# A change to a kernel

A Trainium2 kernel in Tile for eight cores. Each change is traced through the code before it is run; then its result is given, and at the end why.

## The inputs

From the reference program:

~~~python
kernel_name = 'mk_adj_ffn_d1_adj_r2_e0c368'
~~~

The reference program's inputs, by name, type and shape, before any split over the cores:

~~~text
x: bfloat16 [128, 64, 128]
adj: bfloat16 [64, 64]
L0_gnn_W1: bfloat16 [256, 128]
L0_gnn_b1: bfloat16 [256]
L0_gnn_g1: bfloat16 [256]
L0_gnn_be1: bfloat16 [256]
L0_gnn_W2: bfloat16 [128, 256]
L0_gnn_b2: bfloat16 [128]
L0_gnn_g2: bfloat16 [128]
L0_gnn_be2: bfloat16 [128]
L0_ffn_router_w: bfloat16 [8, 128]
L0_ffn_w1: bfloat16 [8, 341, 128]
L0_ffn_w2: bfloat16 [8, 128, 341]
L0_ffn_w3: bfloat16 [8, 341, 128]
~~~

## The kernel

This version passes the check below.

~~~python
import concourse.bass as bass
import concourse.tile as tile
from concourse import mybir
from concourse.libnrt import PhysicalAddress, fabric_of
from concourse.replica_groups import get_dma_mask_from_physical, logical_to_physical_core_id
BF = mybir.dt.bfloat16
F32 = mybir.dt.float32
AF = mybir.ActivationFunctionType
ALU = mybir.AluOpType
AX = mybir.AxisListType
ET = mybir.EngineType
EPS = 1e-5
TOK = 1024
NT = 8
E, H, C = 8, 341, 128
T, Q = 11, 31
NG = 2
KP = 124
NCH = NG * T
HU = 114
CAP = 64
def input_shard_spec():
    return {"x": (("core_a", "core_b", "hbm"), None, None)}
def kernel(tc, ins, outs):
    nc = tc.nc
    with (
        tc.sbuf_pool(name="const", bufs=1) as cp,
        tc.sbuf_pool(name="act", bufs=4) as wp,
        tc.psum_pool(name="ps", bufs=1) as pp,
        tc.manual_schedule(engines={ET.PE, ET.Activation, ET.DVE, ET.Pool, ET.SP}),
    ):
        body(tc, nc, ins, outs[0], cp, wp, pp)
def body(tc, nc, ins, out, cp, wp, pp):
    V, S, G, PE = nc.vector, nc.scalar, nc.gpsimd, nc.tensor
    group = [list(range(8))]
    def sb(shape, dt, name, pool=cp, **kw):
        return pool.tile(shape, dt, name=name, **kw)
    def psum(name, tag, dt):
        return pp.tile([128, 512 if dt is F32 else 1024], dt, name=name, tag=tag, bufs={"g": 6, "w": 1, "d": 1}[tag])
    def psg(name, dt=F32):
        return psum(name, "g", dt)
    def psw(name, dt=F32):
        return psum(name, "w", dt)
    def psd(name, dt=F32):
        return psum(name, "d", dt)
    x_tok = sb([128, NT, C], BF, "x_tok")
    adj = sb([128, 64], BF, "adj")
    xr = ins["x"].rearrange("b n c -> (b n) c").rearrange("(t p) c -> p t c", p=128)
    w1n = sb([128, 2, 128], BF, "w1n")
    w2n = sb([128, 256], BF, "w2n")
    rwn = sb([8, 128], BF, "rwn")
    bn = sb([128, 6], BF, "bn")
    nat = {nm: sb([KP, NG, T * C], BF, nm + "nat") for nm in ("w1", "w3")}
    nat["w2"] = sb([C, E, H], BF, "w2nat")
    for t in (0, 2):
        nc.sync.dma_start(out=x_tok[:, t:t + 2, :], in_=xr[:, t:t + 2, :])
    nc.sync.dma_start(out=w1n[:], in_=ins["L0_gnn_W1"].rearrange("(j p) c -> p j c", p=128))
    for t in (4, 6):
        nc.sync.dma_start(out=x_tok[:, t:t + 2, :], in_=xr[:, t:t + 2, :])
    nc.sync.dma_start(out=w2n[:], in_=ins["L0_gnn_W2"][:, :])
    nc.sync.dma_start(out=rwn[:], in_=ins["L0_ffn_router_w"][:, :])
    for nm in ("w1", "w3"):
        nc.sync.dma_start(
            out=nat[nm][:],
            in_=ins["L0_ffn_" + nm].rearrange("e h c -> (e h c)").rearrange("(g p f) -> p g f", g=NG, p=KP))
    rank = nc.sync.partition_id()
    epsc = sb([128, 1], F32, "epsc")
    V.memset(epsc[:], EPS)
    warm = sb([128, 1], F32, "warm")
    S.activation(warm[:], epsc[:], AF.Sqrt)
    ones_f = sb([128, 128], F32, "ones_f")
    id_f = sb([128, 128], F32, "id_f")
    id2 = sb([64, 2, 64], F32, "id2")
    a64 = sb([64, 2, 64], F32, "a64")
    mhalf = sb([128, 4], F32, "mhalf")
    V.memset(mhalf[:], -0.5)
    G.memset(ones_f[:], 1.0)
    G.affine_select(out=id_f[:], in_=ones_f[:], compare_op=ALU.is_equal, fill=0.0, base=0,
                    pattern=[[-1, 128]], channel_multiplier=1)
    G.dma_start(out=adj[:], in_=ins["adj"][:, :].unsqueeze(0).to_broadcast([2, 64, 64]))
    G.dma_start(out=bn[:, 0:2], in_=ins["L0_gnn_g1"].rearrange("(j p) -> p j", p=128))
    G.dma_start(out=bn[:, 2:4], in_=ins["L0_gnn_be1"].rearrange("(j p) -> p j", p=128))
    jmat = sb([128, 1], BF, "jmat")
    V.memset(jmat[:], 1.0 / C)
    ident = sb([128, 128], BF, "ident")
    V.tensor_copy(ident[:], id_f[:])
    offd = sb([128, 64], BF, "offd")
    for pb in (slice(0, 64), slice(64, 128)):
        V.tensor_scalar(offd[pb, :], id_f[pb, pb], -1.0, 1.0, ALU.mult, ALU.add)
    cmat = sb([128, 128], BF, "cmat")
    V.tensor_scalar(cmat[:], id_f[:], -1.0 / C, None, ALU.add)
    def keep_warm(ps, n):
        for _ in range(n):
            PE.matmul(ps[:, 0:128], lhsT=ident[:], rhs=ident[:], start=True, stop=True)
    idle0 = psw("idle0")
    keep_warm(idle0, 13)
    twice = lambda m: m.unsqueeze(1).to_broadcast([64, 2, 64])
    flat = lambda m: m.rearrange("p a b -> p (a b)")
    V.tensor_copy(id2[:], twice(id_f[0:64, 0:64]))
    dg = psg("dg")
    st = sb([128, NT, 6], F32, "st")
    mv = sb([128, NT, 2], F32, "mv")
    rstd = sb([128, NT], F32, "rstd")
    xTn = sb([128, 2, 512], BF, "xTn")
    w1T = sb([128, 256], BF, "w1T_gnn")
    w1c = sb([128, 256], BF, "w1c")
    w2T = sb([128, 264], BF, "w2T_gnn")
    gs = sb([128, NT, 256], BF, "gs")
    junk = sb([128, 64], F32, "junk")
    rsum = sb([128, 1], F32, "rsum")
    dinv = sb([128, 1], F32, "dinv")
    ahs = sb([64, 3, 64], F32, "ahs")
    V.memset(ahs[:], 0.0)
    ahT = sb([128, 128], BF, "ahT")
    def ln_stats(t):
        V.bn_stats(st[:, t, :], x_tok[:, t, :])
    def ln_aggr(t):
        V.bn_aggr(mv[:, t, :], st[:, t, :])
    def ln_sqrt(hf):
        sl = slice(4 * hf, 4 * hf + 4)
        S.activation(rstd[:, sl], mv[:, sl, 1], AF.Sqrt, bias=epsc[:, 0:1], scale=1.0)
    def ln_rec(hf):
        sl = slice(4 * hf, 4 * hf + 4)
        V.reciprocal(rstd[:, sl], rstd[:, sl])
    xT_ps = [psd("xT_ps0", BF), psg("xT_ps1", BF)]
    def x_trans(ts):
        for t in ts:
            PE.transpose(xT_ps[t // 4][:, t % 4 * 128:(t % 4 + 1) * 128], x_tok[:, t, :], ident[:])
    g_ps = {}
    def lin1(t):
        if t % 2 == 0:
            g_ps[t] = psg(f"g{t}")
        g = g_ps[t // 2 * 2][:, (t % 2) * 256:(t % 2) * 256 + 256]
        g_ps[t, 0] = g
        PE.matmul(g, lhsT=xTn[:, t // 4, (t % 4) * 128:(t % 4 + 1) * 128], rhs=w1c[:], start=True, stop=True)
    def lin1_out(t, eng):
        if eng is S:
            S.activation(gs[:, t, :], g_ps[t, 0], AF.Identity, scale=rstd[:, t:t + 1])
        else:
            eng.tensor_scalar(gs[:, t, :], g_ps[t, 0], rstd[:, t:t + 1], None, ALU.mult)
    x_trans(range(4))
    keep_warm(idle0, 1)
    wt_ps = psg("wt_ps", BF)
    for j in range(2):
        PE.transpose(wt_ps[:, j * 128:(j + 1) * 128], w1n[:, j, :], ident[:])
    keep_warm(idle0, 2)
    x_trans(range(4, 6))
    S.copy(xTn[:, 0, :], xT_ps[0][:, 0:512])
    for t in range(4):
        ln_stats(t)
    G.tensor_tensor(a64[:], twice(adj[0:64, :]), id2[:], ALU.add)
    upto = sb([128, 128], BF, "upto")
    iot = sb([128, CAP, 8], BF, "iot")
    G.affine_select(out=upto[:], in_=ones_f[:], compare_op=ALU.is_ge, fill=0.0, base=0,
                    pattern=[[1, 128]], channel_multiplier=-1)
    G.iota(iot[:], pattern=[[1, CAP], [0, 8]], base=1, channel_multiplier=0, allow_small_or_imprecise_dtypes=True)
    for t in range(4):
        ln_aggr(t)
    ln_sqrt(0)
    V.scalar_tensor_tensor(junk[:], adj[:], 1.0, offd[:], ALU.mult, ALU.mult, accum_out=rsum[:])
    PE.matmul(dg[:, 0:1], lhsT=flat(a64[:]), rhs=ones_f[0:64, 0:1], start=True, stop=True)
    S.copy(w1T[:], wt_ps[:, 0:256])
    S.activation(dinv[:], dg[:, 0:1], AF.Sqrt, bias=rsum[:, 0:1], scale=1.0)
    ln_stats(4)
    ln_rec(0)
    for t in (5, 6):
        ln_stats(t)
    w1c_ps = psg("w1c_ps")
    PE.matmul(w1c_ps[:, 0:256], lhsT=cmat[:], rhs=w1T[:], start=True, stop=True)
    S.copy(w1c[:], w1c_ps[:, 0:256])
    x_trans(range(6, 8))
    keep_warm(psg("idle1"), 2)
    V.reciprocal(dinv[:], dinv[:])
    V.tensor_scalar(ahs[:, 1, :], a64[:, 0, :], dinv[0:64, 0:1], None, ALU.mult)
    ln_stats(7)
    for t in range(4, 8):
        ln_aggr(t)
    for t in range(4):
        lin1(t)
    ahT_ps = psw("ahT_ps")
    for b in range(2):
        PE.matmul(ahT_ps[:, 64 * b:64 * b + 64], lhsT=flat(ahs[:, 1 - b:3 - b, :]), rhs=id_f[0:64, 0:64],
                  start=True, stop=True)
    S.copy(xTn[:, 1, :], xT_ps[1][:, 0:512])
    lin1_out(0, S)
    lin1_out(1, S)
    lin1_out(2, V)
    lin1_out(3, V)
    ln_sqrt(1)
    S.activation(ahT[:], ahT_ps[:, 0:128], AF.Identity, scale=dinv[:, 0:1])
    S.dma_start(out=nat["w2"][:], in_=ins["L0_ffn_w2"].rearrange("e c h -> c e h"))
    ln_rec(1)
    for t in range(4, 8):
        lin1(t)
    for j in range(2):
        PE.transpose(wt_ps[:, 256 + j * 128:256 + (j + 1) * 128], w2n[:, j * 128:(j + 1) * 128], ident[:])
    PE.transpose(wt_ps[:, 512:520], rwn[:], ident[0:8, 0:8])
    for t in range(4, 8):
        lin1_out(t, V if t == 6 else S)
    S.copy(w2T[:], wt_ps[:, 256:520])
    h_ps = [[None, None], [None, None]]
    st1 = sb([128, 2, 2, 6], F32, "st1")
    for nh in range(2):
        for j in range(2):
            p = psg(f"h{j}{nh}")
            for t in range(4):
                PE.matmul(p[:, t * 128:(t + 1) * 128], lhsT=gs[:, 4 * nh + t, j * 128:(j + 1) * 128], rhs=ahT[:],
                          start=True, stop=True)
            V.bn_stats(st1[:, j, nh, :], p[:])
            h_ps[j][nh] = p
    G.dma_start(out=bn[:, 4:5], in_=ins["L0_gnn_g2"].rearrange("(j p) -> p j", p=128))
    G.dma_start(out=bn[:, 5:6], in_=ins["L0_gnn_be2"].rearrange("(j p) -> p j", p=128))
    xT = sb([128, 2, 512], BF, "xT")
    def reorder(eng, dst, src, **kw):
        d = dst.rearrange("c (a b p) -> c a p b", a=2, b=2)
        s = src.rearrange("c (a p b) -> c a p b", a=2, b=2)
        if kw:
            eng.activation(d, s, AF.Identity, **kw)
        else:
            eng.copy(d, s)
    wT = {nm: sb([128, E, 3 * HU], BF, nm + "T") for nm in ("w1", "w3")}
    w2p = sb([C, E, 3 * HU], BF, "w2p")
    w2x = sb([HU, 3 * E, C], BF, "w2x")
    for m in (wT["w1"], wT["w3"], w2p):
        G.memset(m[:, :, H:], 0.0)
    def wtrans(nm, j0):
        ps = {0: psg, 16: psd, 8: psw}[j0](f"tp{nm}{j0}", BF)
        n = min(8, NCH - j0)
        for i in range(n):
            g, t = divmod(j0 + i, T)
            PE.transpose(ps[:, i * KP:(i + 1) * KP], nat[nm][:, g, t * C:(t + 1) * C], ident[0:KP, 0:KP])
        def evac(eng):
            for g in range(NG):
                a, b = max(j0, g * T), min(j0 + n, g * T + T)
                if a < b:
                    d = wT[nm][:, 4 * g:4 * g + 4, (a - g * T) * Q:(b - g * T) * Q]
                    (S.copy if eng is S else V.tensor_copy)(
                        d.rearrange("c e (t q) -> c t e q", q=Q),
                        ps[:, (a - j0) * KP:(b - j0) * KP].rearrange("c (t e q) -> c t e q", e=4, q=Q))
        return evac
    def w2_perm(e0, e1):
        G.tensor_copy(w2p[:, e0:e1, 0:H].rearrange("c e (t q) -> c e t q", q=Q),
                      nat["w2"][:, e0:e1, :].rearrange("c e (q t) -> c e t q", t=T))
    def w2_trans(b, ps, a=0, z=8):
        for i in range(a, z):
            e, k = divmod(8 * b + i, 3)
            PE.transpose(ps[0:HU, i * C:(i + 1) * C], w2p[:, e, k * HU:(k + 1) * HU], ident[:])
        def evac(eng, a=0, z=8):
            (S.copy if eng is S else V.tensor_copy)(
                w2x[:, 8 * b + a:8 * b + z, :].rearrange("p a b -> p (a b)"), ps[0:HU, a * C:z * C])
        return evac
    def exchange(src, n, name):
        rcv = sb([128, 8, n], F32, name)
        with tc.collective(replica_groups=group, shared_outs=[rcv[:]], sems=1, stream=name) as cc:
            inc = cc.remote_dma_broadcast_einops(rcv[:], src, remote_sem=cc.sems[0], repeat="R p f -> S p R f")
            cc.wait_inc(cc.sems[0], inc, acquire=[rcv[:]])
        return rcv
    G.tensor_copy(xT[:, 0, :].rearrange("c (a b p) -> c a p b", a=2, b=2),
                  xTn[:, 0, :].rearrange("c (a p b) -> c a p b", a=2, b=2))
    reorder(S, xT[:, 1, :], xTn[:, 1, :])
    rwc_ps = psw("rwc_ps")
    PE.matmul(rwc_ps[:, 0:8], lhsT=cmat[:], rhs=w2T[:, 256:264], start=True, stop=True)
    rwf = sb([128, 16], F32, "rwf")
    rwb = sb([128, 2, 16], BF, "rwb")
    S.copy(rwf[:, 0:8], rwc_ps[:, 0:8])
    r1 = exchange(st1[:].rearrange("p a b c -> p (a b c)"), 24, "bn1")
    G.tensor_copy(rwf[:, 8:16:2], rwf[:, 1:8:2])
    G.tensor_copy(rwf[:, 9:16:2], rwf[:, 0:8:2])
    wtrans("w1", 0)(S)
    ev = wtrans("w1", 16)
    ev1 = wtrans("w1", 8)
    ev1(S)
    ev(V)
    ev3 = [wtrans("w3", 0), wtrans("w3", 16), wtrans("w3", 8)]
    keep_warm(psg("idle3"), 8)
    bnf = sb([128, 6], F32, "bnf")
    V.tensor_copy(bnf[:], bn[:])
    V.tensor_copy(rwb[:, 0, :], rwf[:])
    V.tensor_tensor(rwb[:, 1, :], rwf[:], rwb[:, 0, :], ALU.subtract)
    cmg = sb([128, 128], F32, "cmg")
    rwg = sb([128, 16], F32, "rwg")
    G.tensor_scalar(cmg[:], cmat[:], bnf[:, 4:5], 1.0, ALU.mult, ALU.mult)
    G.tensor_scalar(rwg[:], rwf[:], bnf[:, 4:5], 1.0, ALU.mult, ALU.mult)
    w2_perm(0, 1)
    mv1 = sb([128, 2, 2], F32, "mv1")
    sd1 = sb([128, 2], F32, "sd1")
    rs1 = sb([128, 2], F32, "rs1")
    gm1 = sb([128, 2], F32, "gm1")
    bi1 = sb([128, 2], F32, "bi1")
    nbe1 = sb([128, 1], F32, "nbe1")
    V.tensor_scalar(nbe1[:], bnf[:, 3:4], -1.0, None, ALU.mult)
    for j in range(2):
        V.bn_aggr(mv1[:, j, :], r1[:, :, 12 * j:12 * j + 12])
    S.activation(sd1[:], mv1[:, :, 1], AF.Sqrt, bias=epsc[:, 0:1], scale=1.0)
    V.tensor_tensor(gm1[:], mv1[:, :, 0], bnf[:, 0:2], ALU.mult)
    V.scalar_tensor_tensor(bi1[:, 0:1], sd1[:, 0:1], bnf[:, 2:3], gm1[:, 0:1], ALU.mult, ALU.subtract)
    V.scalar_tensor_tensor(bi1[:, 1:2], sd1[:, 1:2], nbe1[:, 0:1], gm1[:, 1:2], ALU.mult, ALU.add)
    V.reciprocal(rs1[:], sd1[:])
    w2s = sb([128, 2, 128], BF, "w2s")
    for j in range(2):
        G.tensor_scalar(w2s[:, j, :], w2T[:, j * 128:(j + 1) * 128], rs1[:, j:j + 1], 1.0, ALU.mult, ALU.mult)
    w2_perm(1, 3)
    u = sb([128, 2, TOK], BF, "u")
    for nh in range(2):
        sl = slice(nh * 512, (nh + 1) * 512)
        S.activation(u[:, 0, sl], h_ps[0][nh][:], AF.Relu, bias=bi1[:, 0:1], scale=bnf[:, 0:1])
        V.tensor_scalar(u[:, 1, sl], h_ps[1][nh][:], bnf[:, 1:2], bi1[:, 1:2], ALU.mult, ALU.max)
    def reorder_v(dst, src):
        V.tensor_scalar(dst.rearrange("c (a b p) -> c a p b", a=2, b=2),
                        src.rearrange("c (a p b) -> c a p b", a=2, b=2), nml[:, 0:1], None, ALU.add)
    ob = sb([128, 2, 512], BF, "ob")
    st2 = sb([128, 2, 6], F32, "st2")
    mvl = sb([128, 2], F32, "mvl")
    nml = sb([128, 1], F32, "nml")
    o_ps = []
    for nh in range(2):
        p = psg(f"o{nh}")
        for j in range(2):
            PE.matmul(p[:], lhsT=w2s[:, j, :],
                      rhs=u[:, j, nh * 512:(nh + 1) * 512], start=(j == 0), stop=(j == 1))
        if nh == 0:
            ev3[1](V)
        V.bn_stats(st2[:, nh, :], p[:])
        o_ps.append(p)
    r2 = exchange(st2[:].rearrange("p a b -> p (a b)"), 12, "bn2")
    ev3[2](S)
    ev3[0](S)
    ev2 = [w2_trans(0, psg("tpw20", BF))]
    ev2[0](S, 0, 4)
    xm = [psg("xm0"), psw("xm1")]
    tile_of = lambda m, t: m[:, t // 4, (t % 4) * 128:(t % 4 + 1) * 128]
    def centred(hf, src, w, start):
        for i in range(4):
            PE.matmul(xm[hf][:, i * 128:(i + 1) * 128], lhsT=tile_of(src, 4 * hf + i), rhs=w,
                      start=start and i == 0, stop=False, skip_group_check=True)
    def logits(src, w, start):
        for i in range(8):
            for k in range(2):
                PE.matmul(lg[:, i * 8:(i + 1) * 8], lhsT=tile_of(src, i), rhs=w[:, k, i % 2 * 8:i % 2 * 8 + 8],
                          start=start and i == 0 and k == 0, stop=False, skip_group_check=True)
    for hf in range(2):
        centred(hf, xT, cmat[:], True)
    lg = psd("lg")
    logits(xT, rwb, True)
    idle2 = psg("idle2")
    keep_warm(idle2, 22)
    V.bn_aggr(mvl[:], st2[:].rearrange("p a b -> p (a b)"))
    V.tensor_scalar(nml[:], mvl[:, 0:1], -1.0, None, ALU.mult)
    reorder(S, ob[:, 0, :], o_ps[0][:], bias=nml[:, 0:1], scale=1.0)
    reorder_v(ob[:, 1, :], o_ps[1][:])
    w2_perm(3, 5)
    mv2 = sb([128, 2], F32, "mv2")
    sd2 = sb([128, 1], F32, "sd2")
    rs2 = sb([128, 1], F32, "rs2")
    s2 = sb([128, 1], F32, "s2")
    dmg = sb([128, 1], F32, "dmg")
    t2 = sb([128, 1], F32, "t2")
    t2b = sb([128, 1], BF, "t2b")
    cms = sb([128, 128], BF, "cms")
    rsf = sb([128, 16], F32, "rsf")
    rsb = sb([128, 2, 16], BF, "rsb")
    V.bn_aggr(mv2[:], r2[:].rearrange("p a b -> p (a b)"))
    ev2[0](S, 4, 8)
    S.activation(sd2[:], mv2[:, 1:2], AF.Sqrt, bias=epsc[:, 0:1], scale=1.0)
    zb = sb([128, 1], F32, "zb")
    S.activation(zb[:], sd2[:], AF.Silu, scale=0.0)
    V.scalar_tensor_tensor(dmg[:], mvl[:, 0:1], mv2[:, 0:1], bnf[:, 4:5], ALU.subtract, ALU.mult)
    V.reciprocal(rs2[:], sd2[:])
    V.tensor_scalar(cms[:], cmg[:], rs2[:, 0:1], None, ALU.mult)
    V.scalar_tensor_tensor(t2b[:], dmg[:], rs2[:, 0:1], bnf[:, 5:6], ALU.mult, ALU.add)
    V.tensor_scalar(rsf[:], rwg[:], rs2[:, 0:1], None, ALU.mult)
    V.tensor_copy(rsb[:, 0, :], rsf[:])
    V.tensor_tensor(rsb[:, 1, :], rsf[:], rsb[:, 0, :], ALU.subtract)
    w2_perm(5, 6)
    w2_perm(6, 8)
    ohl = sb([128, 2, 2, 128], BF, "ohl")
    G.memset(ohl[:], 0.0)
    V.scalar_tensor_tensor(t2[:], dmg[:], rs2[:, 0:1], bnf[:, 5:6], ALU.mult, ALU.add)
    V.tensor_tensor(s2[:], rs2[:], bnf[:, 4:5], ALU.mult)
    t2row = t2b[:, 0:1].to_broadcast([128, 128])
    def centred_t2(hf):
        PE.matmul(xm[hf][:].rearrange("p (t c) -> p t c", t=4), lhsT=t2row,
                  rhs=cmat[:].unsqueeze(1).to_broadcast([128, 4, 128]), start=False, stop=False, skip_group_check=True)
    centred(0, ob, cms[:], False)
    centred_t2(0)
    logits(ob, rsb, False)
    PE.matmul(lg[:, 0:64].rearrange("p (t e) -> p t e", e=16), lhsT=t2row,
              rhs=rwb[:, 0:1, :].to_broadcast([128, 4, 16]), start=False, stop=True, skip_group_check=True)
    centred_t2(1)
    centred(1, ob, cms[:], False)
    ones_b = sb([128, 1], BF, "ones_b")
    V.memset(ones_b[:], 1.0)
    m8 = sb([128, 8, 8], F32, "m8")
    mk = sb([128, 8, 8], BF, "mk")
    posm = sb([128, 8, 8], BF, "posm")
    flag = sb([1, 1], mybir.dt.int32, "flag")
    lgv = lg[:, 0:64].rearrange("p (t e) -> p t e", e=8)
    bc = lambda a: a.to_broadcast([128, 8, 8])
    sqj = sb([128, 128], BF, "sqj")
    ss = [sb([128, 4], F32, f"ss{h}") for h in range(2)]
    rs = sb([128, 8], F32, "rs")
    rr = sb([128, 8], F32, "rr")
    xh = sb([128, NT, 128], BF, "xh")
    def sumsq(hf, ts=range(4)):
        for t in ts:
            S.activation(sqj[:], xm[hf][:, t * 128:(t + 1) * 128], AF.Square, accum_out=ss[hf][:, t:t + 1])
    def rstd2(hf):
        sl = slice(4 * hf, 4 * hf + 4)
        V.tensor_scalar(rs[:, sl], ss[hf][:], 1.0 / C, EPS, ALU.mult, ALU.add)
        for a in (4 * hf, 4 * hf + 2) if hf == 0 else ():
            G.tensor_tensor(rr[:, a:a + 2], rs[:, a:a + 2], mhalf[:, 0:2], ALU.pow)
        if hf == 1:
            G.tensor_tensor(rr[:, sl], rs[:, sl], mhalf[:], ALU.pow)
    sumsq(0)
    sumsq(1)
    for t in range(8):
        V.max(m8[:, t, :], lgv[:, t, :])
    rstd2(0)
    V.tensor_tensor(mk[:], lgv, bc(m8[:, :, 1:2]), ALU.is_ge)
    ev2.append(w2_trans(1, psg("tpw21", BF), 0, 4))
    pos = psg("pos")
    PE.matmul(pos[:, 0:64], lhsT=upto[:], rhs=mk[:].rearrange("p t e -> p (t e)"), start=True, stop=True)
    PE.matmul(lg[0:1, 128:192], lhsT=ones_b[:], rhs=mk[:].rearrange("p t e -> p (t e)"), start=True, stop=True)
    keep_warm(idle2, 4)
    ev22 = w2_trans(2, psg("tpw22", BF))
    ev2[1](V, 0, 4)
    V.tensor_tensor(posm[:], pos[:, 0:64].rearrange("p (t e) -> p t e", e=8), mk[:], ALU.mult)
    def xhat(t, eng):
        src = xm[t // 4][:, (t % 4) * 128:(t % 4 + 1) * 128]
        if eng is S:
            S.activation(xh[:, t, :], src, AF.Identity, scale=rr[:, t:t + 1])
        else:
            V.tensor_scalar(xh[:, t, :], src, rr[:, t:t + 1], None, ALU.mult)
    oh = sb([128, NT, CAP, 8], BF, "oh")
    xs = [sb([128, 4, 2, 4, CAP], BF, f"xs{h}") for h in range(2)]
    def onehot(eng, t, dst):
        eng.tensor_tensor(dst, iot[:], posm[:, t:t + 1, :].to_broadcast([128, CAP, 8]), ALU.is_equal)
    def to_slots(t, m, dst, eng, nm):
        p = psg(f"{nm}{t}")
        PE.matmul(p[:], lhsT=xh[:, t, :], rhs=m.rearrange("p k i -> p (k i)"), start=True, stop=True)
        def evac(e=eng, a0=0, a1=4):
            (S.copy if e is S else V.tensor_copy)(
                dst[:, a0:a1, (t % 4) // 2, t % 2::2, :], p[:].rearrange("c (k a i) -> c a i k", a=4, i=2)[:, a0:a1])
        return evac
    dd, th, den, ex, em, em2 = (sb([128, 8, 8], F32, n) for n in ("dd", "th", "den", "ex", "em", "em2"))
    gt = sb([128, 8, 8], BF, "gt")
    s12 = sb([128, 8, 1], F32, "s12")
    def gates_a():
        V.tensor_tensor(dd[:], lgv, bc(m8[:, :, 0:1]), ALU.subtract)
    def gates_b(step):
        if step == 0:
            V.tensor_tensor(dd[:], dd[:], bc(rr[:].unsqueeze(2)), ALU.mult)
        if step == 1:
            S.activation(th[:], dd[:], AF.Tanh, bias=zb[:, 0:1], scale=0.5)
    def gates_c(step):
        if step == 0:
            G.tensor_scalar(den[:], th[:], -1.0, 1.0, ALU.mult, ALU.add)
            V.reciprocal(den[:], den[:])
            G.tensor_scalar(ex[:], th[:], 1.0, 1.0, ALU.add, ALU.mult)
            G.tensor_tensor(ex[:], ex[:], den[:], ALU.mult)
            G.tensor_tensor(em[:], ex[:], mk[:], ALU.mult)
        if step == 1:
            V.scalar_tensor_tensor(em2[:], ex[:], 1e-9, em[:], ALU.mult, ALU.add)
        if step == 2:
            V.tensor_reduce(s12[:, :, 0], em2[:], AX.X, ALU.add)
        if step == 3:
            V.reciprocal(s12[:], s12[:])
            G.tensor_tensor(gt[:], em[:], bc(s12[:]), ALU.mult)
    def gated(eng, t, dst, m):
        eng.tensor_tensor(dst, m.rearrange("p k i -> p i k"), gt[:, t, :].unsqueeze(2).to_broadcast([128, 8, CAP]), ALU.mult)
    ohT = sb([128, NT, 4, 128], BF, "ohT")
    def from_slots(t0, ms, dst, eng, nm):
        p = psg(f"{nm}{t0}", BF)
        for i, m in enumerate(ms):
            for a in range(4):
                PE.transpose(p[:, (4 * i + a) * 128:(4 * i + a + 1) * 128],
                             m[:, 2 * a:2 * a + 2, :].rearrange("p i k -> p (i k)"), ident[:])
        copy = S.copy if eng is S else V.tensor_copy
        if t0 == 4:
            for i, copy in enumerate((S.copy, V.tensor_copy)):
                copy(dst[:, i].rearrange("p a k -> p (a k)"), p[:, i * 512:(i + 1) * 512])
            return
        if t0 < 4:
            copy(dst.rearrange("p t a k -> p (t a k)"), p[:])
            return
        v = p[:].rearrange("p (t a k) -> p t a k", t=2, a=4)
        copy(dst[:, :, 0:3, :], v[:, :, 0:3, :])
        for k in range(2):
            ps = slice(64 * k, 64 * k + 64)
            V.tensor_copy(ohl[ps, :, k, :], v[ps, :, 3, :])
    x1T = sb([128, 2, 512], BF, "x1T")
    def resid(hf):
        G.tensor_scalar(x1T[:, hf, :], ob[:, hf, :], s2[:, 0:1], t2[:, 0:1], ALU.mult, ALU.add)
        G.tensor_tensor(x1T[:, hf, :], x1T[:, hf, :], xT[:, hf, :], ALU.add)
    def up(src, n, nm, split=False):
        s = sb([HU, 512], BF, "s", wp, bufs=6)
        h = sb([HU, 512], BF, "h", wp, bufs=8)
        parts = (slice(0, 1), slice(1, 2)) if split else (slice(0, 2),)
        w = 512 // len(parts)
        ps = []
        for j, ss_ in enumerate(parts):
            ps.append((psg(f"p1_{nm}_{n}_{j}"), psg(f"p3_{nm}_{n}_{j}")))
            for p, nw in zip(ps[j], ("w1", "w3")):
                for i in range(2):
                    e, k = divmod(2 * n + i, 3)
                    x = src[:, e // 2, ss_, 1:3, :] if e % 2 else src[:, e // 2, ss_, 0:4:3, :]
                    PE.matmul(p[0:HU, i * w // 2:(i + 1) * w // 2].rearrange("p (s x k) -> p s x k", x=2, k=CAP),
                              lhsT=wT[nw][:, e, k * HU:(k + 1) * HU], rhs=x, start=True, stop=True)
        def cut(j, c):
            return s[:, c], h[:, c], ps[j][0][0:HU, c.start - j * w:c.stop - j * w], \
                ps[j][1][0:HU, c.start - j * w:c.stop - j * w]
        def act(c=slice(0, 512)):
            s_, _, p1, _ = cut(c.start // w, c)
            S.activation(s_, p1, AF.Silu)
        def fin(c=slice(0, 512)):
            s_, h_, _, p3 = cut(c.start // w, c)
            V.tensor_tensor(h_, p3, s_, ALU.mult)
        return h, act, fin
    def down(yb, h, n, split=False):
        for i in range(2):
            e, k = divmod(2 * n + i, 3)
            for s in range(2):
                bank, o = (yb[s], e % 2 * 128) if isinstance(yb, list) else (yb, (e % 2 * 2 + s) * 128)
                PE.matmul(bank[:, o:o + 128], lhsT=h[:, (2 * s + i if split else 2 * i + s) * 128:][:, 0:128],
                          rhs=w2x[:, 2 * n + i, :], start=(e % 2 == 0 and k == 0 and (s == 0 or isinstance(yb, list))),
                          stop=(k == 2), skip_group_check=True)
    def up_pair(n, sp):
        s = sb([HU, 512], BF, "s", wp, bufs=6)
        h = sb([HU, 512], BF, "h", wp, bufs=8)
        p1, p3 = (psg(f"{p}_q{sp}_{n}") for p in ("p1", "p3"))
        for p, nw in ((p1, "w1"), (p3, "w3")):
            for i in range(4):
                e, k = divmod(4 * n + i, 3)
                x = xs[1][:, e // 2, sp, 1:3, :] if e % 2 else xs[1][:, e // 2, sp, 0:4:3, :]
                PE.matmul(p[0:HU, i * 128:(i + 1) * 128].rearrange("p (x k) -> p x k", x=2),
                          lhsT=wT[nw][:, e, k * HU:(k + 1) * HU], rhs=x, start=True, stop=True)
        def act(c=slice(0, 512)):
            S.activation(s[:, c], p1[0:HU, c], AF.Silu)
        def fin(c=slice(0, 512)):
            V.tensor_tensor(h[:, c], p3[0:HU, c], s[:, c], ALU.mult)
        return h, act, fin
    def down_pair(banks, h, n):
        for i in range(4):
            e, k = divmod(4 * n + i, 3)
            bank, o, first = banks(e)
            PE.matmul(bank[:, o:o + 128], lhsT=h[:, i * 128:(i + 1) * 128], rhs=w2x[:, 4 * n + i, :],
                      start=first and k == 0, stop=(k == 2), skip_group_check=True)
    Y = [sb([128, 4, 2, 2, 128], BF, f"Y{h}") for h in range(2)]
    def y_half(eng, dst, src):
        (S.copy if eng is S else V.tensor_copy)(dst, src)
    Yl = sb([128, 2, 128], BF, "Yl")
    def combine_last(bank, o, t):
        for k in range(2):
            PE.matmul(bank[:, o:o + 128], lhsT=ohl[:, t - 6, k, :], rhs=Yl[:, (t + k) % 2, :],
                      start=False, stop=k == 1, skip_group_check=True)
    def y_out(a, yb):
        yt = sb([128, 2, 2, 128], BF, "yt", wp, bufs=3)
        S.copy(yt[:].rearrange("p e s c -> p (e s c)"), yb[:])
        nc.sync.dma_start(out=Y[0][0:64, a], in_=yt[0:64])
        for x in range(2):
            nc.sync.dma_start(out=Y[0][64:128, a, x], in_=yt[64:128, 1 - x])
    def y_out_pair(sp, yb, a, n, eng=V, parts=(0, 1)):
        v = yb[:, 0:n * 256].rearrange("p (a e c) -> p a e c", a=n, e=2)
        if 0 in parts:
            S.copy(Y[1][0:64, a:a + n, :, sp, :], v[0:64])
        for x in range(2) if 1 in parts else ():
            (S.copy if eng is S else V.tensor_copy)(Y[1][64:128, a:a + n, x, sp, :], v[64:128, :, 1 - x])
    def combine(bank, o, t, src, eps_, first, last):
        for a in eps_:
            PE.matmul(bank[:, o:o + 128], lhsT=ohT[:, t, a, :], rhs=src[:, a, t % 2, (t % 4) // 2, :],
                      start=first and a == eps_[0], stop=False, skip_group_check=True)
        if last:
            PE.matmul(bank[:, o:o + 128], lhsT=tile_of(x1T, t), rhs=ident[:], start=False, stop=t < 6,
                      skip_group_check=True)
    def overflow(hf):
        def own(shape, dt, name):
            return sb(shape, dt, f"{name}_o{hf}")
        p1, p3 = (psg(f"{n}_o{hf}") for n in ("p1", "p3"))
        psb = psw(f"psb_o{hf}", BF)
        xhT, gsm, gT, tsel, esel, gTd, gB, s, h = (
            own([128, 512], BF, "xhT"), own([128, 4, 8], BF, "gsm"), own([32, 128], BF, "gT"),
            own([32, 4], F32, "tsel"), own([32, 8], BF, "esel"), own([32, 4, 128], BF, "gTd"),
            own([HU, 512], BF, "gB"), own([HU, 512], BF, "s"), own([HU, 512], BF, "h"))
        for t in range(4):
            PE.transpose(psb[:, t * 128:(t + 1) * 128], xh[:, 4 * hf + t, :], ident[:])
        S.copy(xhT[:], psb[:, 0:512])
        V.scalar_tensor_tensor(gsm[:], posm[:, 4 * hf:4 * hf + 4, :], float(CAP), gt[:, 4 * hf:4 * hf + 4, :], ALU.is_gt,
                               ALU.mult)
        PE.transpose(psb[0:32, 512:640], gsm[:].rearrange("p t e -> p (t e)"), ident[:])
        V.tensor_copy(gT[:], psb[0:32, 512:640])
        idv = id_f[0:32, 0:32].rearrange("p (t e) -> p t e", e=8)
        V.tensor_reduce(tsel[:], idv, AX.X, ALU.add)
        for i in range(2):
            V.tensor_tensor(esel[:, i::2], idv[:, 0, i::2], idv[:, 2, i::2], ALU.add)
            for t in (1, 3):
                V.tensor_tensor(esel[:, i::2], esel[:, i::2], idv[:, t, 1 - i::2], ALU.add)
        V.tensor_tensor(gTd[:], gT[:].unsqueeze(1).to_broadcast([32, 4, 128]),
                        tsel[:].unsqueeze(2).to_broadcast([32, 4, 128]), ALU.mult)
        acc = psw(f"acc_o{hf}")
        for e in range(E):
            PE.matmul(p3[0:HU, :], lhsT=esel[:, e:e + 1].to_broadcast([32, HU]),
                      rhs=gTd[:].rearrange("p t k -> p (t k)"), start=True, stop=True)
            S.copy(gB[:], p3[0:HU, :])
            for k in range(3):
                ks = slice(k * HU, (k + 1) * HU)
                PE.matmul(p1[0:HU, :], lhsT=wT["w1"][:, e, ks], rhs=xhT[:], start=True, stop=True)
                PE.matmul(p3[0:HU, :], lhsT=wT["w3"][:, e, ks], rhs=xhT[:], start=True, stop=True)
                S.activation(s[:], p1[0:HU, :], AF.Silu)
                V.tensor_tensor(h[:], p3[0:HU, :], s[:], ALU.mult)
                V.tensor_tensor(h[:], h[:], gB[:], ALU.mult)
                PE.matmul(acc[:], lhsT=w2x[:, 3 * e + k, :], rhs=h[:], start=e == 0 and k == 0,
                          stop=e == E - 1 and k == 2)
        V.tensor_tensor(x1T[:, hf, :], x1T[:, hf, :], acc[:], ALU.add)
    yo = [sb([128, 512], BF, f"yo{hf}") for hf in range(2)]
    gath = sb([128, 8, 2, 512], BF, "gath")
    rank0 = lambda arm: arm.logical - arm.logical % 8
    orow = out.rearrange("b n c -> (b n) c").rearrange("(r h a p b) c -> h a p r (b c)", r=8, h=2, a=2, b=2)
    def evac(hf, o, n, bank, eng=S):
        (S.copy if eng is S else V.tensor_copy)(yo[hf][:, o:o + n], bank[:, 0:n])
    def send(cc, pieces):
        for arm in tc.SwitchCoreId([ET.Pool], n=128):
            r = arm.logical % 8
            dst = PhysicalAddress.from_phys(logical_to_physical_core_id(rank0(arm)))
            for k, hf, a, ps in pieces:
                cs = slice(a * 256, (a + 1) * 256)
                g = gath[ps, :, hf, cs]
                if r == 0:
                    if k == 0:
                        cc.wait_entry_barrier(synchronizes=[gath[:]])
                    cc.wait_inc(cc.sems[k], sum(
                        get_dma_mask_from_physical(logical_to_physical_core_id(arm.logical + q),
                                                   arm.pa.phys).bit_count() for q in range(1, 8)), acquire=[g])
                else:
                    cc.remote_dma(g[:, r, :], yo[hf][ps, cs], remote_sem=cc.sems[k], pid=dst.pnc, routing_id=dst.rid,
                                  dma_engine_mask=get_dma_mask_from_physical(arm.pa.phys, dst.phys))
        with tc.If(rank == 0):
            for hf, a in sorted({p[1:3] for p in pieces}):
                nc.sync.dma_start(out=orow[hf, a][:, 0:1, :], in_=yo[hf][:, a * 256:(a + 1) * 256].unsqueeze(1))
            for _, hf, a, ps in pieces:
                nc.sync.dma_start(out=orow[hf, a][ps, 1:8, :], in_=gath[ps, 1:8, hf, a * 256:(a + 1) * 256])
    ND = 12
    IF0, IF1 = 14, 16
    NQ = 6
    def moe(cc):
        hs, fv = {}, []
        yb = {}
        def banks(sp):
            def of(e):
                a = e // 2
                if (sp, a) == (1, 3):
                    return yb[sp, e], 0, True
                return yb[sp, a // 2], (a % 2 * 2 + e % 2) * 128, e % 4 == 0
            return of
        def downs(n):
            if n < ND:
                a = n // 3
                if n % 3 == 0:
                    yb[a] = (psd, psw)[a % 2](f"y0{a}")
                down(yb[a], hs.pop(n), n, split=n == 0)
                if n % 3 == 2:
                    y_out(a, yb[a])
                return
            sp, k = divmod(n - ND, NQ)
            if k % 3 == 0:
                yb[sp, k // 3] = (psd, psw)[k // 3](f"y1{sp}{k // 3}")
            if (sp, k) == (1, 4):
                for e in (6, 7):
                    yb[1, e] = psg(f"y1{e}")
            down_pair(banks(sp), hs.pop(n), k)
            if k % 3 == 2 and (sp, k) != (1, 5):
                y_out_pair(sp, yb[sp, k // 3], k // 3 * 2, 2, parts=(0, 1) if sp == 0 else (0,))
        def spread(n):
            if n == 0:
                evs[3](S, 1, 4)
                gates_a()
                gates_b(0)
            if n == 2:
                gates_b(1)
                gates_c(0)
            if n in (1, 2, 3, 4):
                xhat(n + 3, S)
            if n == 2:
                ev2.append(w2_trans(1, psg("tpw21b", BF), 4, 8))
            if n == 3:
                ev2[2](S, 4, 8)
                gates_c(1)
            if n == 4:
                gates_c(2)
            if n == 7:
                for t in range(4, 8):
                    gated(G, t, oh_g[:, t], oh[:, t])
                resid(1)
            if n in (3, 4, 5, 6):
                onehot(V, n + 1, oh[:, n + 1])
            if n == 4:
                gates_c(3)
                for t in range(4):
                    gated(G, t, oh_g[:, t], oh[:, t])
            if n == 5:
                ev22(V, 0, 4)
            if n == 6:
                ev22(V, 4, 8)
            if n in (6, 7, 8, 9):
                to_slots(n - 2, oh[:, n - 2], xs[1], S, "d")()
            if n in (10, 12, 15, 17):
                t0 = {10: 0, 12: 2, 15: 4, 17: 6}[n]
                from_slots(t0, [oh_g[:, t0], oh_g[:, t0 + 1]], ohT[:, t0:t0 + 2], V if n in (10, 15) else S, "t")
            if n == 8:
                fv.append(nc.values_load(flag[0:1, 0:1], engines=[ET.PE, ET.Activation, ET.DVE],
                                         min_val=1, max_val=128,
                                         skip_runtime_bounds_check_because="the number of a 128-token tile's tokens"))
            if n in (IF0, IF1):
                with tc.If(fv[0] > CAP):
                    overflow((IF0, IF1).index(n))
            if n == 18:
                bank = psg("yt0")
                for t in range(4):
                    combine(bank, t * 128, t, Y[0], range(4), t == 0, True)
                evac(0, 0, 512, bank)
                send(cc, [(a, 0, a, slice(0, 128)) for a in range(2)])
            if n == 21:
                bank = psg("yt1a")
                for t in (4, 5):
                    combine(bank, t % 2 * 128, t, Y[1], range(4), t == 4, True)
                evac(1, 0, 256, bank)
                send(cc, [(2, 1, 0, slice(0, 128))])
        for n in range(2 * ND):
            if n < ND:
                h, act, fin = up(xs[0], n, "0", split=n == 0)
            else:
                h, act, fin = up_pair((n - ND) % NQ, (n - ND) // NQ)
            hs[n] = h
            for c in (slice(0, 256), slice(256, 512)) if n in (0, 2 * ND - 1) else (slice(0, 512),):
                act(c)
                fin(c)
            spread(n)
            if n >= 2:
                downs(n - 2)
        y_out_pair(1, yb[1, 0], 0, 2, S, (1,))
        downs(2 * ND - 2)
        y_out_pair(1, yb[1, 1], 2, 1)
        last = [psg("yt6"), psg("yt7")]
        downs(2 * ND - 1)
        for t in (6, 7):
            combine(last[t - 6], 0, t, Y[1], (0, 1), True, True)
        for t in (6, 7):
            combine(last[t - 6], 0, t, Y[1], (2,), False, False)
        for e in (6, 7):
            (S.copy, V.tensor_copy)[e - 6](Yl[:, e - 6, :], yb[1, e][:, 0:128])
        for t in (6, 7):
            combine_last(last[t - 6], 0, t)
            evac(1, 256 + (t - 6) * 128, 128, last[t - 6], (S, V)[t - 6])
        send(cc, [(3 + k, 1, 1, slice(64 * k, 64 * k + 64)) for k in range(2)])
    oh_g = sb([128, NT, 8, CAP], BF, "oh_g")
    for t in range(4):
        xhat(t, S)
    for t in range(4):
        onehot(V, t, oh[:, t])
        if t == 0:
            rstd2(1)
    evs = [to_slots(t, oh[:, t], xs[0], S, "d") for t in range(4)]
    for t in range(4):
        evs[t](S if t < 2 else V, 0, 1)
    evs[0](S, 1, 4)
    evs[1](S, 1, 4)
    evs[2](V, 1, 4)
    V.tensor_reduce(flag[:], lg[0:1, 128:192], AX.X, ALU.max)
    resid(0)
    with tc.collective(replica_groups=group, shared_outs=[gath[:]], sems=6, stream="out") as cc:
        moe(cc)
~~~

## The check

Each version is built for the chip and then run in the instruction-level simulator with its race detector on. The run must end, and the outputs must be finite and agree with the reference within bounds. A version can fail by a data race, a semaphore race, a deadlock, NaN or inf, wrong values, a read of memory that it has not written, or a refusal by the build. The simulator fills memory that was never written with NaN and refuses most reads of bytes that still belong to an earlier tile. Tile gives a tile its slot at its first write; tiles of one tag take their slots in the order in which the code first writes them, while other ready work may be reordered; a deadlock over slots is found when the kernel is built. The race detector takes semaphore waits and drains, with what follows from them, as order. Queue order serves between TensorE's matmuls and transposes, except in the row-tile case below; on another engine it does not order a compute instruction's write after an earlier compute instruction's read, whatever the distance. It also counts as data races, when nothing orders them, two engines on one PSUM bank and 32-partition quadrant, reads included; two matmuls from different row tiles of one tiling mode into one bank and quadrant; and two Pool instructions in which different Q7 cores both read or both write the same 16 partitions, the cores being counted from each operand's start partition. A wait on an engine's compute instruction covers its earlier compute instructions. Most reads of SBUF or PSUM bytes last written under another tensor's name are refused, padding included.

## Change 1, to the kernel above

~~~diff
--- before.py
+++ after.py
@@ -492,46 +492,14 @@
     def resid(hf):
         G.tensor_scalar(x1T[:, hf, :], ob[:, hf, :], s2[:, 0:1], t2[:, 0:1], ALU.mult, ALU.add)
         G.tensor_tensor(x1T[:, hf, :], x1T[:, hf, :], xT[:, hf, :], ALU.add)
-    def up(src, n, nm, split=False):
+    def up(q, n):
         s = sb([HU, 512], BF, "s", wp, bufs=6)
         h = sb([HU, 512], BF, "h", wp, bufs=8)
-        parts = (slice(0, 1), slice(1, 2)) if split else (slice(0, 2),)
-        w = 512 // len(parts)
-        ps = []
-        for j, ss_ in enumerate(parts):
-            ps.append((psg(f"p1_{nm}_{n}_{j}"), psg(f"p3_{nm}_{n}_{j}")))
-            for p, nw in zip(ps[j], ("w1", "w3")):
-                for i in range(2):
-                    e, k = divmod(2 * n + i, 3)
-                    x = src[:, e // 2, ss_, 1:3, :] if e % 2 else src[:, e // 2, ss_, 0:4:3, :]
-                    PE.matmul(p[0:HU, i * w // 2:(i + 1) * w // 2].rearrange("p (s x k) -> p s x k", x=2, k=CAP),
-                              lhsT=wT[nw][:, e, k * HU:(k + 1) * HU], rhs=x, start=True, stop=True)
-        def cut(j, c):
-            return s[:, c], h[:, c], ps[j][0][0:HU, c.start - j * w:c.stop - j * w], \
-                ps[j][1][0:HU, c.start - j * w:c.stop - j * w]
-        def act(c=slice(0, 512)):
-            s_, _, p1, _ = cut(c.start // w, c)
-            S.activation(s_, p1, AF.Silu)
-        def fin(c=slice(0, 512)):
-            s_, h_, _, p3 = cut(c.start // w, c)
-            V.tensor_tensor(h_, p3, s_, ALU.mult)
-        return h, act, fin
-    def down(yb, h, n, split=False):
-        for i in range(2):
-            e, k = divmod(2 * n + i, 3)
-            for s in range(2):
-                bank, o = (yb[s], e % 2 * 128) if isinstance(yb, list) else (yb, (e % 2 * 2 + s) * 128)
-                PE.matmul(bank[:, o:o + 128], lhsT=h[:, (2 * s + i if split else 2 * i + s) * 128:][:, 0:128],
-                          rhs=w2x[:, 2 * n + i, :], start=(e % 2 == 0 and k == 0 and (s == 0 or isinstance(yb, list))),
-                          stop=(k == 2), skip_group_check=True)
-    def up_pair(n, sp):
-        s = sb([HU, 512], BF, "s", wp, bufs=6)
-        h = sb([HU, 512], BF, "h", wp, bufs=8)
-        p1, p3 = (psg(f"{p}_q{sp}_{n}") for p in ("p1", "p3"))
+        p1, p3 = (psg(f"{p}_q{q}_{n}") for p in ("p1", "p3"))
         for p, nw in ((p1, "w1"), (p3, "w3")):
             for i in range(4):
                 e, k = divmod(4 * n + i, 3)
-                x = xs[1][:, e // 2, sp, 1:3, :] if e % 2 else xs[1][:, e // 2, sp, 0:4:3, :]
+                x = xs[q // 2][:, e // 2, q % 2, 1:3, :] if e % 2 else xs[q // 2][:, e // 2, q % 2, 0:4:3, :]
                 PE.matmul(p[0:HU, i * 128:(i + 1) * 128].rearrange("p (x k) -> p x k", x=2),
                           lhsT=wT[nw][:, e, k * HU:(k + 1) * HU], rhs=x, start=True, stop=True)
         def act(c=slice(0, 512)):
@@ -539,7 +507,7 @@
         def fin(c=slice(0, 512)):
             V.tensor_tensor(h[:, c], p3[0:HU, c], s[:, c], ALU.mult)
         return h, act, fin
-    def down_pair(banks, h, n):
+    def down(banks, h, n):
         for i in range(4):
             e, k = divmod(4 * n + i, 3)
             bank, o, first = banks(e)
@@ -553,13 +521,13 @@
         for k in range(2):
             PE.matmul(bank[:, o:o + 128], lhsT=ohl[:, t - 6, k, :], rhs=Yl[:, (t + k) % 2, :],
                       start=False, stop=k == 1, skip_group_check=True)
-    def y_out(a, yb):
+    def y_out(sp, yb, a):
         yt = sb([128, 2, 2, 128], BF, "yt", wp, bufs=3)
-        S.copy(yt[:].rearrange("p e s c -> p (e s c)"), yb[:])
-        nc.sync.dma_start(out=Y[0][0:64, a], in_=yt[0:64])
+        S.copy(yt[:].rearrange("p a e c -> p (a e c)"), yb[:])
+        nc.sync.dma_start(out=Y[0][0:64, a:a + 2, :, sp, :], in_=yt[0:64])
         for x in range(2):
-            nc.sync.dma_start(out=Y[0][64:128, a, x], in_=yt[64:128, 1 - x])
-    def y_out_pair(sp, yb, a, n, eng=V, parts=(0, 1)):
+            nc.sync.dma_start(out=Y[0][64:128, a:a + 2, x, sp, :], in_=yt[64:128, :, 1 - x])
+    def y_out1(sp, yb, a, n, eng=V, parts=(0, 1)):
         v = yb[:, 0:n * 256].rearrange("p (a e c) -> p a e c", a=n, e=2)
         if 0 in parts:
             S.copy(Y[1][0:64, a:a + n, :, sp, :], v[0:64])
@@ -638,42 +606,40 @@
                 nc.sync.dma_start(out=orow[hf, a][:, 0:1, :], in_=yo[hf][:, a * 256:(a + 1) * 256].unsqueeze(1))
             for _, hf, a, ps in pieces:
                 nc.sync.dma_start(out=orow[hf, a][ps, 1:8, :], in_=gath[ps, 1:8, hf, a * 256:(a + 1) * 256])
-    ND = 12
     IF0, IF1 = 14, 16
-    NQ = 6
+    ND = 6
     def moe(cc):
         hs, fv = {}, []
         yb = {}
-        def banks(sp):
+        def banks(q):
             def of(e):
                 a = e // 2
-                if (sp, a) == (1, 3):
-                    return yb[sp, e], 0, True
-                return yb[sp, a // 2], (a % 2 * 2 + e % 2) * 128, e % 4 == 0
+                if (q, a) == (3, 3):
+                    return yb[q, e], 0, True
+                return yb[q, a // 2], (a % 2 * 2 + e % 2) * 128, e % 4 == 0
             return of
         def downs(n):
-            if n < ND:
-                a = n // 3
-                if n % 3 == 0:
-                    yb[a] = (psd, psw)[a % 2](f"y0{a}")
-                down(yb[a], hs.pop(n), n, split=n == 0)
-                if n % 3 == 2:
-                    y_out(a, yb[a])
-                return
-            sp, k = divmod(n - ND, NQ)
+            q, k = divmod(n, ND)
             if k % 3 == 0:
-                yb[sp, k // 3] = (psd, psw)[k // 3](f"y1{sp}{k // 3}")
-            if (sp, k) == (1, 4):
+                yb[q, k // 3] = (psd, psw)[k // 3](f"y{q}{k // 3}")
+            if (q, k) == (3, 4):
                 for e in (6, 7):
-                    yb[1, e] = psg(f"y1{e}")
-            down_pair(banks(sp), hs.pop(n), k)
-            if k % 3 == 2 and (sp, k) != (1, 5):
-                y_out_pair(sp, yb[sp, k // 3], k // 3 * 2, 2, parts=(0, 1) if sp == 0 else (0,))
+                    yb[q, e] = psg(f"y{q}_{e}")
+            down(banks(q), hs.pop(n), k)
+            if k % 3 == 2 and q < 2:
+                y_out(q, yb[q, k // 3], k // 3 * 2)
+            if k % 3 == 2 and q > 1 and (q, k) != (3, 5):
+                y_out1(q - 2, yb[q, k // 3], k // 3 * 2, 2, parts=(0, 1) if q == 2 else (0,))
         def spread(n):
             if n == 0:
-                evs[3](S, 1, 4)
                 gates_a()
                 gates_b(0)
+                for t in (2, 3):
+                    onehot(V, t, oh[:, t])
+            if n in (0, 1):
+                xhat(n + 2, S)
+            if n in (2, 3):
+                to_slots(n, oh[:, n], xs[0], S, "d")()
             if n == 2:
                 gates_b(1)
                 gates_c(0)
@@ -682,16 +648,17 @@
             if n == 2:
                 ev2.append(w2_trans(1, psg("tpw21b", BF), 4, 8))
             if n == 3:
-                ev2[2](S, 4, 8)
+                ev2[2](V, 4, 8)
                 gates_c(1)
             if n == 4:
                 gates_c(2)
-            if n == 7:
+            if n == 8:
                 for t in range(4, 8):
                     gated(G, t, oh_g[:, t], oh[:, t])
                 resid(1)
-            if n in (3, 4, 5, 6):
-                onehot(V, n + 1, oh[:, n + 1])
+            if n in (3, 4, 7, 8):
+                t = {3: 4, 4: 5, 7: 6, 8: 7}[n]
+                onehot(V, t, oh[:, t])
             if n == 4:
                 gates_c(3)
                 for t in range(4):
@@ -700,8 +667,9 @@
                 ev22(V, 0, 4)
             if n == 6:
                 ev22(V, 4, 8)
-            if n in (6, 7, 8, 9):
-                to_slots(n - 2, oh[:, n - 2], xs[1], S, "d")()
+            if n in (6, 8, 11, 13):
+                t = {6: 4, 8: 5, 11: 6, 13: 7}[n]
+                to_slots(t, oh[:, t], xs[1], S, "d")()
             if n in (10, 12, 15, 17):
                 t0 = {10: 0, 12: 2, 15: 4, 17: 6}[n]
                 from_slots(t0, [oh_g[:, t0], oh_g[:, t0 + 1]], ohT[:, t0:t0 + 2], V if n in (10, 15) else S, "t")
@@ -724,46 +692,42 @@
                     combine(bank, t % 2 * 128, t, Y[1], range(4), t == 4, True)
                 evac(1, 0, 256, bank)
                 send(cc, [(2, 1, 0, slice(0, 128))])
-        for n in range(2 * ND):
-            if n < ND:
-                h, act, fin = up(xs[0], n, "0", split=n == 0)
-            else:
-                h, act, fin = up_pair((n - ND) % NQ, (n - ND) // NQ)
+        NN = 4 * ND
+        for n in range(NN):
+            h, act, fin = up(*divmod(n, ND))
             hs[n] = h
-            for c in (slice(0, 256), slice(256, 512)) if n in (0, 2 * ND - 1) else (slice(0, 512),):
+            for c in (slice(0, 256), slice(256, 512)) if n == NN - 1 else (slice(0, 512),):
                 act(c)
                 fin(c)
             spread(n)
             if n >= 2:
                 downs(n - 2)
-        y_out_pair(1, yb[1, 0], 0, 2, S, (1,))
-        downs(2 * ND - 2)
-        y_out_pair(1, yb[1, 1], 2, 1)
+        y_out1(1, yb[3, 0], 0, 2, S, (1,))
+        downs(NN - 2)
+        y_out1(1, yb[3, 1], 2, 1)
         last = [psg("yt6"), psg("yt7")]
-        downs(2 * ND - 1)
+        downs(NN - 1)
         for t in (6, 7):
             combine(last[t - 6], 0, t, Y[1], (0, 1), True, True)
         for t in (6, 7):
             combine(last[t - 6], 0, t, Y[1], (2,), False, False)
         for e in (6, 7):
-            (S.copy, V.tensor_copy)[e - 6](Yl[:, e - 6, :], yb[1, e][:, 0:128])
+            (S.copy, V.tensor_copy)[e - 6](Yl[:, e - 6, :], yb[3, e][:, 0:128])
         for t in (6, 7):
             combine_last(last[t - 6], 0, t)
             evac(1, 256 + (t - 6) * 128, 128, last[t - 6], (S, V)[t - 6])
         send(cc, [(3 + k, 1, 1, slice(64 * k, 64 * k + 64)) for k in range(2)])
     oh_g = sb([128, NT, 8, CAP], BF, "oh_g")
-    for t in range(4):
+    for t in range(2):
         xhat(t, S)
-    for t in range(4):
+    for t in range(2):
         onehot(V, t, oh[:, t])
-        if t == 0:
-            rstd2(1)
-    evs = [to_slots(t, oh[:, t], xs[0], S, "d") for t in range(4)]
-    for t in range(4):
-        evs[t](S if t < 2 else V, 0, 1)
+    rstd2(1)
+    evs = [to_slots(t, oh[:, t], xs[0], S, "d") for t in range(2)]
+    for t in range(2):
+        evs[t](S, 0, 1)
     evs[0](S, 1, 4)
-    evs[1](S, 1, 4)
-    evs[2](V, 1, 4)
+    evs[1](V, 1, 4)
     V.tensor_reduce(flag[:], lg[0:1, 128:192], AX.X, ALU.max)
     resid(0)
     with tc.collective(replica_groups=group, shared_outs=[gath[:]], sems=6, stream="out") as cc:
~~~

### Trace

1. The diff in order.
 - `up` loses the split form and becomes `up(q, n)`, with two `g`-tag banks `p1_q`, `p3_q`. It reads `xs[q // 2]` at tile pair `q % 2`.
 - The old `down` and `up_pair` go; `down_pair` becomes `down`.
 - `y_out(sp, yb, a)` now writes `Y[0]` for two expert pairs of one `sp`; `y_out_pair` becomes `y_out1`.
 - `ND` becomes 6, with 24 trips. `banks` and `downs` index by `q`, tags `d`, `w` and two `g`.
 - `spread`: tiles 2 and 3 get xhat, onehot and to_slots inside the loop; `ev2[2]` moves to V; the `gated` block for tiles 4 to 7 moves from trip 7 to trip 8; onehot of 4 to 7 moves to trips 3, 4, 7, 8; their to_slots move to 6, 8, 11, 13.
 - The prologue handles only tiles 0 and 1, then `rstd2(1)`.

2. `up`: does each trip find its slots written? Trips run `divmod(n, 6)`: n=0..5 is q=0, n=6..11 is q=1, n=12..17 is q=2, n=18..23 is q=3. `to_slots` writes `dst[:, a0:a1, (t % 4) // 2, t % 2::2, :]`, so q=0 needs tiles 0, 1, q=1 needs 2, 3, q=2 needs 4, 5, q=3 needs 6, 7. Tiles 0 and 1 are evacuated in two parts before `moe`; 2 and 3 at n=2, 3 (used from n=6); 4, 5 at n=6, 8 (used from 12); 6, 7 at n=11, 13 (used from 18). Every slot comes first.

3. Expert order within a pair: even e takes positions 0 and 3, odd e takes 1:3. Odd tiles carry swapped experts because `rwf[:, 8:16:2]` copies `rwf[:, 1:8:2]`. So position 3 (odd tile, i=1) is the even expert. Rows 0 to 63 of a down result are thus the even tile for even e and the odd tile for odd e, and the `1 - x` for partitions 64:128 undoes it, now in `y_out` as in `y_out1`. The layouts meet.

4. `y_out` shapes: `Y[0][0:64, a:a + 2, :, sp, :]` is [64, 2, 2, 128], equal to `yt[0:64]`. `Y[0][64:128, a:a + 2, x, sp, :]` is [64, 2, 128], equal to `yt[64:128, :, 1 - x]`. Calls come at k=2 and k=5 for q=0, 1 with a=0 and 2, so all of `Y[0]` is covered by `downs(11)` in trip 13, ahead of the combine at n=18.

5. PSUM accumulation: `first` is `e % 4 == 0` with k=0, so a single start clears each bank, and e=1..3 find their columns' bits clear and overwrite, as the Trainium skill's PSUM page allows for disjoint columns. In q=3, e=6 and 7 have their own banks with `True`. These do not clear each other.

6. Tag slots. `d`: `lg` is last read by `gates_a` at n=0; `y00` first writes at n=2. `w`: `xm1` is last read by `xhat(7)` at n=4; `y01` first writes in `downs(3)`, trip 5. At n=14 the overflow takes `w` after `downs(11)` released `y11`; at n=16 `downs(13)` has touched only `d` of q=2. `g`, six slots: at n=0 `xm0`, `tpw22`, p1, p3 are live, four. At n=1 `xhat(3)` ends `xm0`. At n=2 `d2` and `tpw21b` arrive after p1, p3 are read. At the end, `y3_6`, `y3_7`, `yt6`, `yt7` are four. No ring is seen.

7. `w2x` for `down`: `downs(n)` reads rows 4n to 4n+3. Rows 12 to 15 come from `ev2[2](V, 4, 8)` at n=3 and are read at n=5; rows 16 to 19 at n=5 before a read at n=6; rows 20 to 23 at n=6 before n=7. Closed by those lines.

8. xhat and rr: tiles 2, 3 use `rr[:, 0:4]` from `rstd2(0)`; tiles 4 to 7 at n=1..4 use `rstd2(1)` from the prologue. `gates_b(0)` reads all of `rr` at n=0, after both. Onehot of 2, 3 at n=0 precedes their to_slots at n=2, 3.

9. The first gated block: at n=4 it reads `oh[:, t]` for t=0..3, written in the prologue and n=0. `gt` is written just above it by `gates_c(3)`. Fine.

10. The second gated block: is `oh[:, 7]` written before it? The printed order inside `spread` is first `if n == 8: for t in range(4, 8): gated(G, t, oh_g[:, t], oh[:, t])`, then `resid(1)`, then `if n in (3, 4, 7, 8)` with `t = {3: 4, 4: 5, 7: 6, 8: 7}[n]` and `onehot(V, t, oh[:, t])`. By trip: n=3 writes tile 4, n=4 tile 5, n=7 tile 6. On trip 8 the gated block runs first and reads tiles 4, 5, 6, 7; only afterwards does `onehot` write tile 7. No other line writes `oh[:, 7]`: the prologue writes 0, 1 and trip 0 writes 2, 3. Before the change, onehot 7 fell at n=6 and gated at n=7.

11. Could the order be mended by dependency tracking? The read is traced before the write, so the tracked edge is write-after-read: V's onehot waits for G's multiply. `oh` is a `const` tile with its own slot, already first written through tile 0, so slot allocation raises nothing. The bytes of `oh[:, 7]` (512 bf16, 1024 bytes per partition) have no earlier writer, and the simulator holds NaN there.

12. Consequence: `oh_g[:, 7]` takes NaN, `from_slots(6, ...)` at n=17 moves it into `ohT` and `ohl`, and tile 7's combine would carry it to `yo[1]`. `to_slots(7)` at n=13 reads the later, correct `oh`.

13. Weighing: slots, banks, shapes and weights close. The read of `oh[:, 7]` by the GpSimd multiply on trip 8 is certain on every schedule. It is met first as a read of never-written memory; the NaN in the output is its later trace. The forecast is a failure by an unwritten read, with NaN as the nearest alternative label.

Verdict before the run: it reads memory that it has not written, or goes out of bounds (chance of passing: 3 in 100).

### Result

The version read memory that it had not written, or went out of bounds.

~~~text
concourse.bass_interp.WorkerFailure: Worker process crashed during simulation: 1 (exit code 1), 2 (exit code 1), 3 (exit code 1), 4 (exit code 1), 5 (exit code 1), 6 (exit code 1), 7 (exit code 1), 8 (exit code 1)
Worker 1 raised RuntimeError: Attempt to read data for sbuf tensor oh_605 (id: 89) accessed memory that's uninitialized
(The other workers' errors are in this exception's `raised`, and on stderr.)
~~~

## Trying a fix

Step 10 found this fault. The message's sbuf tensor `oh_605` (id 89) is `oh`, and its uninitialized bytes are `oh[:, 7]`, read by `gated` on trip 8. The repair must put `onehot` of tile 7 ahead; swapping the two blocks keeps both on trip 8.

~~~diff
--- before.py
+++ after.py
@@ -653,11 +653,11 @@
             if n == 4:
                 gates_c(2)
+            if n in (3, 4, 7, 8):
+                t = {3: 4, 4: 5, 7: 6, 8: 7}[n]
+                onehot(V, t, oh[:, t])
             if n == 8:
                 for t in range(4, 8):
                     gated(G, t, oh_g[:, t], oh[:, t])
                 resid(1)
-            if n in (3, 4, 7, 8):
-                t = {3: 4, 4: 5, 7: 6, 8: 7}[n]
-                onehot(V, t, oh[:, t])
             if n == 4:
                 gates_c(3)
~~~

The multiply of tile 7 now follows its one-hot write, so the tracked edge is read-after-write and every byte of `oh` has a writer. No tile, bank or count changes, and the vector one-hot waits for nothing of that block. The remaining risk is a second fault in the four-quarter loop that the early stop hid, such as a layout slip in `y_out` or a race over `Y[0]`; the traced shapes make it unlikely. Chance of passing: 88 in 100.

The patched version passed the check.

The run confirms that placing `onehot` above the `gated` block on trip 8 removes the unwritten read, and that no second fault lay behind it in the simulator; the patched version was not run on a chip. The patch cures the fault, adds no order beyond the needed write before read, and gives up no part of the change. Writing tile 7's one-hot on trip 7 would be another place to mend.

## Why change 1 failed

The deciding rule, that memory must be written before it is read, comes from the check and its message. In the kernel before the change, the same order of blocks was safe because tile 7's one-hot fell at `n == 6` and the gating at `n == 7`. A chip (not run) would be harmed too: by the code, `oh_g[:, 7]` would be built from leftover bytes and reach the output through `ohT` and `ohl`.

The trace in hindsight. The cause was found before the run. Step 10 decided it, and step 11 rightly adds that dependency tracking yields only a write-after-read edge; both hold. Recounted: `oh[:, 7]` is 64 × 8 = 512 bf16 elements, 1024 bytes per partition, and `downs(11)` falls in trip 13. The NaN path of step 12 was not reached, as the read itself stopped the run. The doubts on slots, the `Y[0]` layout and the `w2x` rows (steps 3 to 7) are settled for the simulator, since the patched version, which differs only in the order of two blocks, passed.

To carry over. When work is moved between trips of a hand-scheduled loop body, check for each tile that its producing block stands before the loop, runs on an earlier trip, or stands higher in the same trip, than each block that reads it.
